# A change to a kernel

A Trainium2 kernel in raw Bass. Each change is traced through the code before it is run; then its result is given, and at the end why.

## The inputs

From the reference program:

~~~python
kernel_name = 'mk_flamingo_gated_d2_seqx_r4_70efb1'
~~~

The reference program's inputs, by name, type and shape:

~~~text
x: float32 [16, 256, 512]
ctx_2048: float32 [16, 256, 512]
g_xattn: float32 [2]
g_ffn: float32 [2]
L0_ffn_gate_w: float32 [2048, 512]
L0_ffn_up_w: float32 [2048, 512]
L0_ffn_down_w: float32 [512, 2048]
L1_xattn_decay: float32 []
L1_xattn_W_in: float32 [512, 512]
L1_xattn_b_in: float32 [512]
L1_xattn_W_out: float32 [512, 512]
L1_xattn_b_out: float32 [512]
L1_xattn_gamma: float32 [512]
L1_xattn_beta: float32 [512]
L1_ffn_gate_up_packed: int32 [2816, 64]
L1_ffn_gate_up_scales: float16 [4, 2816]
L1_ffn_down_packed: int32 [512, 176]
L1_ffn_down_scales: float16 [11, 512]
~~~

## The kernel

This version passes the check below. Parts that the changes do not touch are left out, as marked.

~~~python
from contextlib import ExitStack
import concourse.bass as bass
from concourse import mybir
from concourse.alu_op_type import AluOpType as ALU
F32 = mybir.dt.float32
F32R = mybir.dt.float32r
F16 = mybir.dt.float16
I32 = mybir.dt.int32
ACT = mybir.ActivationFunctionType
AX = mybir.AxisListType
P = 128
LN_EPS = 1e-5
RMS_EPS = 1e-6
BLOCK = 32
# ... lines 15 to 19 left out
def run_pipeline(loop, n_items, unroll, peel, stages):
    most = max(lag for lag, _ in stages)
    start = most + peel
    rounds = max(0, n_items - start) // unroll
    def tick(t, base):
        for lag, body in stages:
            if base is not None:
                body(base + (t - lag), (t - lag) % unroll)
            elif 0 <= t - lag < n_items:
                body(t - lag, (t - lag) % unroll)
    for t in range(start):
        tick(t, None)
    if rounds:
        with loop(0, (rounds - 1) * unroll + 1, unroll) as base:
            for t in range(start, start + unroll):
                tick(t, base)
    for t in range(start + rounds * unroll, n_items + most):
        tick(t, None)
def wait_item(eng, sem, n, back=0, per=1, of=None):
    if isinstance(n, int) and n < back:
        return
    eng.wait_ge(sem, (n - back) * per + (per if of is None else of + 1))
def wait_slot(eng, sem, n, slot, slots, dmas=1):
    eng.wait_ge(sem, (n - slot % slots) * (16 * dmas // slots) + 16 * dmas)
def own_wait(eng, passed):
    eng.sem_inc(passed, 1)
class Memory:
    def __init__(self, nc, ctx):
        self.nc, self.ctx = nc, ctx
    def sbuf(self, name, shape, dtype=F32):
        return self.ctx.enter_context(self.nc.sbuf_tensor(name, shape, dtype))
    def psum(self, name, shape=(P, 512)):
        return self.ctx.enter_context(self.nc.psum_tensor(name, list(shape), F32))
    def sem(self, name):
        return self.ctx.enter_context(self.nc.semaphore(name))
    def sems(self, name, n):
        return [self.sem(f"{name}{i}") for i in range(n)]
# ... lines 57 to 60 left out
def attend(nc, io, shared):
    B, S, D = io["x"].shape
    ST, DB = S // P, D // P
    U = 4
    SCALE = float(D) ** -0.5
    with ExitStack() as ctx:
# ... lines 67 to 81 left out
        bias = m.sbuf("exp_bias", [P, 2, DB])
# ... lines 83 to 96 left out
        summ = m.sbuf("summary_rows", [B, D])
# ... lines 98 to 102 left out
        x_loaded, x_stored = m.sems("x_loaded", U), m.sems("x_stored", U)
# ... lines 104 to 118 left out
        block = ctx.enter_context(nc.Block())
# ... lines 120 to 126 left out
        def _(sp):
# ... lines 128 to 175 left out
        def _(pool):
# ... lines 177 to 180 left out
            pool.affine_select(out=ident[:], in_=ident[:], compare_op=ALU.not_equal, fill=1.0,
                               base=0, pattern=[[-1, P]], channel_multiplier=1).then_inc(const_order, 1)
# ... lines 183 to 204 left out
        def _(act):
# ... lines 206 to 218 left out
            def exps(n, slot):
                h = slot % 2
                wait_item(act, out_ready, n, back=2, per=ST)
                for e in range(DB):
# ... lines 223 to 227 left out
                    act.activation(E[:, e % 2], pS[e][:], ACT.Exp, bias=bias[:, h, e:e + 1], scale=SCALE,
                                   accum_out=zsum[:, h, e:e + 1]).then_inc(exps_ready, 1)
# ... lines 230 to 233 left out
        def _(dve):
# ... lines 235 to 298 left out
            dve.tensor_scalar(bw[:], bin_[:], sumw[:, 0:1], None, ALU.mult).then_inc(states_ready, 1)
            dve.wait_ge(states_psum, 1)
            dve.wait_ge(states_ready, 3)
            for e in range(DB):
                dve.tensor_scalar(states[:, e], pS[e][:, 0:B], bw[:, e:e + 1], None, ALU.add).then_inc(states_ready, 1)
            dve.wait_ge(summary_psum, 1)
            dve.tensor_copy(summ[:], pO[0][0:B, :]).then_inc(summary_ready, 1)
        @block.tensor
        def _(pe):
# ... lines 308 to 314 left out
            def scores(n, slot):
                h = slot % 2
                wait_slot(pe, c_loaded[h], n, slot, 2, dmas=2)
# ... lines 318 to 351 left out
def mx_front(dve, order, first, src, V, M, scale, rinv, ready):
    blocks = src.rearrange("p (k i) -> p k i", i=BLOCK)
    Vb = V.rearrange("p (k i) -> p k i", i=BLOCK)
    dve.tensor_reduce(scale, blocks, AX.X, ALU.max, apply_absolute_value=True).then_inc(order, 1)
    dve.wait_ge(order, first + 1)
    dve.tensor_scalar(scale, scale, 1.0 / FP8_MAX, SCALE_MIN, ALU.mult, ALU.max).then_inc(order, 1)
    dve.wait_ge(order, first + 2)
    dve.reciprocal(rinv, scale).then_inc(order, 1)
    dve.wait_ge(order, first + 3)
    dve.tensor_tensor(Vb, blocks, rinv.unsqueeze(2).to_broadcast([P, 512 // BLOCK, BLOCK]), ALU.mult).then_inc(order, 1)
    dve.wait_ge(order, first + 4)
    dve.tensor_scalar(M.bitcast(I32), V.bitcast(I32), EXPONENT, HALF_BIT, ALU.bitwise_and,
                      ALU.bitwise_or).then_inc(order, 1)
    dve.wait_ge(order, first + 5)
    dve.tensor_scalar(M, M, 1.5 * 2.0 ** -6, 2.0 ** 20, ALU.max, ALU.mult).then_inc(order, 1)
    dve.wait_ge(order, first + 6)
    dve.tensor_tensor(V, V, M, ALU.add).then_inc(ready, 1)
MX_STEPS = 6
def mx_weights(nc, io, shared, W):
    (Gp, Dp) = W
    F, D = io["down_w"].shape[1], io["down_w"].shape[0]
    NG = 2 * F // P
    DT = D // P
    ND = DT * F // 512
    U, KB = 4, 512 // P
    with ExitStack() as ctx:
# ... lines 378 to 381 left out
        scale = m.sbuf("w_scales", [P, 2, 512 // BLOCK])
        rinv = m.sbuf("w_scale_inverses", [P, 512 // BLOCK])
        pT = [m.psum(f"pWT{i}") for i in range(U)]
        w_loaded = m.sems("w_loaded", U)
        w_order, w_front, w_sub, w_deq = m.sem("w_order"), m.sem("w_front"), m.sem("w_sub"), m.sem("w_deq")
        w_turned, w_hi, w_lo = m.sem("w_turned"), m.sem("w_hi"), m.sem("w_lo")
        block = ctx.enter_context(nc.Block())
# ... lines 389 to 400 left out
        def _(sp):
            for first, count, _ in passes:
                def load(n, slot, first=first):
                    wait_item(sp, w_front, n + first, back=U)
                    sp.dma_start(L[:, slot], source(first, n, slot)).then_inc(w_loaded[slot], 16)
                run_pipeline(sp.Fori, count, U, U, [(0, load)])
        @block.vector
        def _(dve):
            for first, count, place in passes:
                def quantise(n, slot, first=first):
                    i, h = n + first, slot % 2
                    wait_slot(dve, w_loaded[slot], i, slot, U)
                    wait_item(dve, w_turned, i, back=2)
                    wait_item(dve, w_deq, i, back=2)
                    mx_front(dve, w_order, i * MX_STEPS, L[:, slot], V[:, h], M[:, h], scale[:, h], rinv[:], w_front)
                def lo(n, slot, first=first, place=place):
                    wait_item(dve, w_hi, n + first)
                    dve.tensor_tensor(place(1, n, slot), pT[slot][:].rearrange("p (k i) -> p k i", i=P),
                                      place(0, n, slot).bitcast(F32), ALU.subtract).then_inc(w_lo, 1)
                run_pipeline(dve.Fori, count, U, 2, [(0, quantise), (2, lo)])
        @block.gpsimd
        def _(pool):
            for first, count, _ in passes:
                def dequantise(n, slot, first=first):
                    i, h = n + first, slot % 2
                    wait_item(pool, w_front, i)
                    pool.tensor_tensor(V[:, h], V[:, h], M[:, h], ALU.subtract).then_inc(w_sub, 1)
                    wait_item(pool, w_sub, i)
                    Vb = V[:, h].rearrange("p (k i) -> p k i", i=BLOCK)
                    pool.tensor_tensor(Vb, Vb, scale[:, h].unsqueeze(2).to_broadcast([P, 512 // BLOCK, BLOCK]),
                                       ALU.mult).then_inc(w_deq, 1)
                run_pipeline(pool.Fori, count, U, 0, [(0, dequantise)])
        @block.tensor
        def _(pe):
            for first, count, _ in passes:
                def turn(n, slot, first=first):
                    i, h = n + first, slot % 2
                    wait_item(pe, w_deq, i)
                    wait_item(pe, w_lo, i, back=U)
                    for k in range(KB):
                        mm = pe.transpose(pT[slot][:, k * P:(k + 1) * P], V[:, h, k * P:(k + 1) * P], shared["ident"][:])
                    mm.then_inc(w_turned, 1)
                run_pipeline(pe.Fori, count, U, U, [(0, turn)])
        @block.scalar
        def _(act):
            for first, count, place in passes:
                def hi(n, slot, first=first, place=place):
                    wait_item(act, w_turned, n + first)
                    act.activation(place(0, n, slot), pT[slot][:].rearrange("p (k i) -> p k i", i=P),
                                   ACT.Copy).then_inc(w_hi, 1)
                run_pipeline(act.Fori, count, U, 0, [(0, hi)])
def mx_ffn(nc, io, shared, W):
    Gp, Dp = W
    F, D = io["down_w"].shape[1], io["down_w"].shape[0]
    T = shared["x1"].shape[0]
    NT, DB, NC, KB = T // P, D // P, F // 512, 512 // P
    U = 4
    with ExitStack() as ctx:
# ... lines 459 to 472 left out
        pY = [m.psum(f"pY{i}") for i in range(2)]
        pH, pX = m.psum("pHT"), m.psum("pXT")
        x_loaded, x_stored = m.sems("x_loaded2", U), m.sems("x_stored2", U)
# ... lines 476 to 483 left out
        block = ctx.enter_context(nc.Block())
# ... lines 485 to 487 left out
        def _(sp):
            def load(n, slot):
                sp.dma_start(X[:, slot], shared["x1"][bass.ds(n * P, P), :]).then_inc(x_loaded[slot], 16)
            def store(n, slot):
                wait_item(sp, y_added, n)
                sp.dma_start(shared["x2"][bass.ds(n * P, P), :], X[:, slot]).then_inc(x_stored[slot], 16)
            for n in range(U):
                load(n, n)
            with sp.Fori(0, NT - 2 * U + 1, U) as base:
                for j in range(U):
                    store(base + j, j)
                    wait_slot(sp, x_stored[j], base + j, j, U)
                    load(base + (j + U), j)
            for j in range(U):
                store(NT - U + j, j)
            for j in range(U):
                wait_slot(sp, x_stored[j], NT - U + j, j, U)
        @block.tensor
        def _(pe):
# ... lines 507 to 512 left out
            def gate_up(n, slot, c):
# ... lines 514 to 535 left out
            def down(n, slot, c):
# ... lines 537 to 544 left out
            stages = []
# ... lines 546 to 553 left out
        def _(act):
            def silu(n, slot, c):
                wait_item(act, gu_ready, n, per=NC, of=c)
                if c < 2:
                    wait_item(act, h_turned, n, back=1, per=NC, of=c + 2)
                else:
                    wait_item(act, h_turned, n, per=NC, of=c - 2)
                act.activation(V[:, c % 2], pG[c % 2][:], ACT.Silu).then_inc(silu_ready, 1)
            def h_part(n, slot, c):
                wait_item(act, h_turned, n, per=NC, of=c)
                if c:
                    wait_item(act, down_done, n, per=NC, of=c - 1)
                else:
                    wait_item(act, down_done, n, back=1, per=NC)
                act.activation(HT[0][:], pH[:].rearrange("p (k i) -> p k i", i=P), ACT.Copy).then_inc(h_hi, 1)
            def x_part(n, slot):
                wait_item(act, x_turned, n)
                wait_item(act, gu_ready, n, back=2, per=NC)
                act.activation(XT[0][:, slot % 2], pX[:].rearrange("p (k i) -> p k i", i=P), ACT.Copy).then_inc(x_hi, 1)
            stages = []
            for c in range(NC):
                stages.append(per_chunk(1, silu, c - 1) if c else per_chunk(2, silu, NC - 1))
                stages.append(per_chunk(2, h_part, c + 1) if c + 1 < NC else per_chunk(1, h_part, 0))
            stages.append((0, x_part))
            run_pipeline(act.Fori, NT, U, 2, stages)
        @block.vector
        def _(dve):
            def norm_stats(n, slot):
                wait_slot(dve, x_loaded[slot], n, slot, U)
# ... lines 583 to 587 left out
            def norm_quantise(n, slot):
                wait_item(dve, rstd_ready, n)
                wait_item(dve, x_turned, n, back=1)
                dve.tensor_scalar(XV[:], X[:, slot], mv[:, 0:1], rstd[:, 0:1], ALU.subtract, ALU.mult).then_inc(normed, 1)
# ... lines 592 to 594 left out
            def hidden(n, slot, c):
                wait_item(dve, silu_ready, n, per=NC, of=c)
                V_ = V[:, c % 2]
                dve.tensor_tensor(V_, V_, pU[c % 2][:], ALU.mult).then_inc(h_ready, 1)
# ... lines 599 to 603 left out
                if c == 2:
                    wait_item(dve, x_sub, n + 1 if not isinstance(n, int) else min(n + 1, NT - 1))
                mx_front(dve, h_order, (n * NC + c) * MX_STEPS, V_, V_, M[:], hscale[:, c % 2], rinv[:], h_front)
            def h_part(n, slot, c):
                wait_item(dve, h_hi, n, per=NC, of=c)
                dve.tensor_tensor(HT[1][:], pH[:].rearrange("p (k i) -> p k i", i=P), HT[0][:].bitcast(F32),
                                  ALU.subtract).then_inc(h_lo, 1)
            def x_part(n, slot):
                wait_item(dve, x_hi, n)
                dve.tensor_tensor(XT[1][:, slot % 2], pX[:].rearrange("p (k i) -> p k i", i=P),
                                  XT[0][:, slot % 2].bitcast(F32), ALU.subtract).then_inc(x_lo, 1)
            def add_y(n, slot):
                wait_item(dve, down_done, n, per=NC)
                dve.scalar_tensor_tensor(out=X[:, slot], in0=pY[slot % 2][:], scalar=shared["gates"][:, 2:3],
                                         in1=X[:, slot], op0=ALU.mult, op1=ALU.add).then_inc(y_added, 1)
            stages = []
            for c in range(NC):
                stages.append(per_chunk(1, hidden, c - 1) if c else per_chunk(2, hidden, NC - 1))
                stages.append(per_chunk(2, h_part, c + 1) if c + 1 < NC else per_chunk(1, h_part, 0))
                if c == 0:
                    stages.append((0, norm_stats))
                if c == 2:
                    stages.append((0, norm_quantise))
            stages.append((2, add_y))
            stages.append((0, x_part))
            run_pipeline(dve.Fori, NT, U, 2, stages)
        @block.gpsimd
        def _(pool):
            def rstd_of(n, slot):
                wait_item(pool, mv_ready, n)
                own_wait(pool, shared["passed_pool"])
                pool.tensor_scalar(veps[:], mv[:, 1:2], LN_EPS, None, ALU.add).then_inc(veps_ready, 1)
                wait_item(pool, veps_ready, n)
                pool.tensor_tensor(rstd[:], veps[:], shared["minus_half"][:, 0:1], ALU.pow).then_inc(rstd_ready, 1)
            def back(front, sub, deq, i, V_, scale):
                Vb = V_.rearrange("p (k i) -> p k i", i=BLOCK)
                pool.wait_ge(front, i + 1)
                pool.tensor_tensor(V_, V_, M[:], ALU.subtract).then_inc(sub, 1)
                pool.wait_ge(sub, i + 1)
                pool.tensor_tensor(Vb, Vb, scale.unsqueeze(2).to_broadcast([P, 512 // BLOCK, BLOCK]),
                                   ALU.mult).then_inc(deq, 1)
            def x_back(n, slot):
                back(x_front, x_sub, x_deq, n, XV[:], xscale[:])
            def h_back(n, slot, c):
                back(h_front, h_sub, h_deq, n * NC + c, V[:, c % 2], hscale[:, c % 2])
            stages = []
            for c in range(NC):
                stages.append(per_chunk(1, h_back, c - 1) if c else per_chunk(2, h_back, NC - 1))
                if c == 0:
                    stages.append((0, rstd_of))
                if c == 2:
                    stages.append((0, x_back))
            run_pipeline(pool.Fori, NT, U, 2, stages)
def mx_layer(nc, io, shared):
    F, D = io["down_w"].shape[1], io["down_w"].shape[0]
    with ExitStack() as ctx:
        m = Memory(nc, ctx)
        W = ([m.sbuf(f"gate_upT_{s}", [P, D // P, 2 * F], F32R) for s in ("hi", "lo")],
# ... lines 662 to 748 stand in the diff
    F = io["fp4_inner"]
    DB, FB = D // P, F // P
    GT = 512 // P
    NG = T // (GT * P)
# ... lines 753 to 777 stand in the diff
        x_turned, x_hi, x_lo = m.sem("x3_turned"), m.sem("x3_hi"), m.sem("x3_lo")
        gu_ready, silu_ready, h_ready = m.sem("gu3_ready"), m.sem("silu3_ready"), m.sem("h3_ready")
        h_hi, h_lo, down_done = m.sem("h3_hi"), m.sem("h3_lo"), m.sem("down3_done")
        squared, meps_ready, rrms_ready, grms_ready = (m.sem(n) for n in ("squared", "meps_r", "rrms_r", "grms_r"))
        y_added = m.sem("y3_added")
        block = ctx.enter_context(nc.Block())
        gates, minus_half = shared["gates"], shared["minus_half"]
# ... lines 785 to 810 stand in the diff
            for j in range(U):
                store(NG - U + j, j)
            for j in range(U):
# ... lines 814 to 819 stand in the diff
            dve.wait_ge(affine_ready, 2)
            def statistics(src, n, k):
                wait_item(dve, normed, n, per=3, of=k - 1) if k else wait_item(dve, normed, n, back=1, per=3)
                for t in range(GT):
                    ins = dve.bn_stats(stats[:, t], src[:, t])
                ins.then_inc(stats_ready, 1)
                wait_item(dve, stats_ready, n, per=3, of=k)
                own_wait(dve, shared["passed_dve"])
                for t in range(GT):
                    ins = dve.bn_aggr(mv[:, t], stats[:, t])
                ins.then_inc(mv_ready, 1)
            def normalise(dst, src, n, k):
                wait_item(dve, rstd_ready, n, per=3, of=k)
                for t in range(GT):
                    ins = dve.tensor_scalar(dst[:, t], src[:, t], mv[:, t, 0:1], rstd[:, t:t + 1], ALU.subtract, ALU.mult)
                ins.then_inc(normed, 1)
            def mix_1(n, slot):
                wait_slot(dve, x_loaded[slot], n, slot, U)
                statistics(X[:, slot], n, 0)
            def mix_2(n, slot):
                wait_item(dve, x_turned, n, back=1, per=GT)
                normalise(Z, X[:, slot], n, 0)
            def mix_3(n, slot):
                wait_item(dve, summed, n)
                statistics(Z, n, 1)
            def mix_4(n, slot):
                normalise(Z, Z, n, 1)
            def mix_5(n, slot):
                wait_item(dve, scaled, n)
                dve.tensor_tensor(Z[:], Z[:], beta[:].unsqueeze(1).to_broadcast([P, GT, D]), ALU.add).then_inc(shifted, 1)
                wait_item(dve, shifted, n)
                dve.tensor_tensor(X[:, slot], X[:, slot], Z[:], ALU.add).then_inc(mixed, 1)
                wait_item(dve, mixed, n)
                statistics(X[:, slot], n, 2)
            def mix_6(n, slot):
                normalise(Z[:].rearrange("p t (g j w) -> p t g w j", g=DB, j=8),
                          X[:, slot].rearrange("p t (g w j) -> p t g w j", g=DB, j=8), n, 2)
            def x_part(n, slot):
                for t in range(GT):
                    wait_item(dve, x_hi, n, per=GT, of=t)
                    use = (slot - 1) % U * USES + FB + t // 2
                    bank = (pG, pU)[t % 2][use % 2]
                    dve.tensor_tensor(XT[1][:, slot, :, t * P:(t + 1) * P], bank[:].rearrange("p (k i) -> p k i", i=P),
                                      XT[0][:, slot, :, t * P:(t + 1) * P].bitcast(F32), ALU.subtract).then_inc(x_lo, 1)
            def hidden(n, slot, b):
                use = slot * USES + b
                h = b % 2
                wait_item(dve, silu_ready, n, per=FB, of=b)
                dve.tensor_tensor(H[:, h], H[:, h], pU[use % 2][:], ALU.mult).then_inc(h_ready, 1)
                wait_item(dve, h_hi, n, per=FB, of=b)
                dve.tensor_tensor(HT[1][:, h], H[:, h], HT[0][:, h].bitcast(F32), ALU.subtract).then_inc(h_lo, 1)
            def add_y(n, slot):
                wait_item(dve, rrms_ready, n)
                dve.tensor_scalar(grms[:], rrms[:], gates[:, 3:4], None, ALU.mult).then_inc(grms_ready, 1)
                wait_item(dve, grms_ready, n)
# ... lines 875 to 886 stand in the diff
            pool.wait_ge(affine_ready, 2)
            def rstd_of(n, slot, k):
                wait_item(pool, mv_ready, n, per=3, of=k)
                own_wait(pool, shared["passed_pool"])
# ... lines 891 to 908 stand in the diff
                own_wait(pool, shared["passed_pool"])
# ... lines 910 to 916 stand in the diff
                use = slot * USES + b
                h = b % 2
                wait_item(act, gu_ready, n, per=FB, of=b)
                if b >= 2:
# ... lines 921 to 926 stand in the diff
                    wait_item(act, down_done, n, per=FB, of=b - 2)
                else:
                    wait_item(act, down_done, n, back=1, per=FB)
                act.activation(HT[0][:, h], H[:, h], ACT.Copy).then_inc(h_hi, 1)
            def x_part(n, slot):
                for t in range(GT):
                    use = (slot - 1) % U * USES + FB + t // 2
                    bank = (pG, pU)[t % 2][use % 2]
                    wait_item(act, x_turned, n, per=GT, of=t)
                    act.activation(XT[0][:, slot, :, t * P:(t + 1) * P], bank[:].rearrange("p (k i) -> p k i", i=P),
                                   ACT.Copy).then_inc(x_hi, 1)
            def squares_of(n, slot):
                wait_item(act, down_done, n, per=FB)
                wait_item(act, meps_ready, n, back=1)
# ... lines 941 to 948 stand in the diff
            def gate_up(n, slot, b):
                use = slot * USES + b
# ... lines 951 to 956 stand in the diff
                    for g in range(DB):
                        mm = split_matmul(pe, bank[:], [gate_w(s, g, b, up) for s in (0, 1)],
                                          [x[:, slot, g] for x in XT], g == 0, g == DB - 1)
                mm.then_inc(gu_ready, 1)
            def down(n, slot, b):
                wait_item(pe, h_hi, n, per=FB, of=b)
                wait_item(pe, h_lo, n, per=FB, of=b)
                for t in range(GT):
                    if b == 0:
                        wait_item(pe, y_added, n, back=1, per=GT, of=t)
                    mm = split_matmul(pe, pY[t][:], [h[:, b % 2, t * P:(t + 1) * P] for h in HT],
                                      [down_w(s, b) for s in (0, 1)], b == 0, b == FB - 1)
                mm.then_inc(down_done, 1)
            def turn(n, slot):
                wait_item(pe, normed, n, per=3)
                for t in range(GT):
                    use = (slot - 1) % U * USES + FB + t // 2
                    bank = (pG, pU)[t % 2][use % 2]
                    if t % 2 == 0:
                        wait_item(pe, h_ready, n, back=1, per=FB, of=FB - 2 + t // 2)
# ... lines 977 to 979 left out
            stages = []
            for b in range(FB):
                stages.append((1, lambda n, slot, b=b: gate_up(n, slot, b)))
                if b:
                    stages.append((1, lambda n, slot, b=b: down(n, slot, b - 1)))
            stages.append((0, turn))
            stages.append((1, lambda n, slot: down(n, slot, FB - 1)))
            run_pipeline(pe.Fori, NG, U, 2, stages)
def fp4_layer(nc, io, shared, out):
    D, F = shared["x2"].shape[1], io["fp4_inner"]
# ... lines 990 to 996 stand in the diff
    T = B * S
    with ExitStack() as ctx:
        m = Memory(nc, ctx)
        shared = {
            "gates": m.sbuf("tanh_gates", [P, 4]), "ident": m.sbuf("identity", [P, P]),
            "minus_half": m.sbuf("minus_half", [P, 4]),
            **{f"passed_{e}": m.sem(f"passed_{e}") for e in ("sp", "dve", "pool")},
            "x1": nc.dram_tensor("x_after_attention", [T, D], F32, kind="Internal").ap(),
            "x2": nc.dram_tensor("x_after_mx_ffn", [T, D], F32, kind="Internal").ap(),
            "summary": nc.dram_tensor("summary", [B, D], F32, kind="Internal").ap(),
        }
        attend(nc, io, shared)
        mx_layer(nc, io, shared)
        fp4_layer(nc, io, shared, out)
def kernel(**inputs):
    import concourse.bacc as bacc
    import numpy as np
    from concourse.bass_utils import run_bass_kernel_spmd
# ... lines 1015 to 1027 stand in the diff
        "g_xattn": a["g_xattn"], "g_ffn": a["g_ffn"],
        "gate_up_w": np.concatenate([a["L0_ffn_gate_w"], a["L0_ffn_up_w"]]), "down_w": a["L0_ffn_down_w"],
        "decay": a["L1_xattn_decay"].reshape(1, 1), "W_inT": a["L1_xattn_W_in"].T, "W_outT": a["L1_xattn_W_out"].T,
        "b_in": a["L1_xattn_b_in"].reshape(D // P, P).T, "b_out": a["L1_xattn_b_out"],
        "gamma": a["L1_xattn_gamma"], "beta": a["L1_xattn_beta"],
        "fp4_packed": np.tile(words, (8, 1)), "fp4_scales": scales,
        "nibble_shifts": np.stack([nibble, 28 - nibble], axis=1),
    }
    arrays = {f"in_{name}": np.ascontiguousarray(value) for name, value in arrays.items()}
    nc = bacc.Bacc("TRN2", target_bir_lowering=False, num_devices=1, dynamic_dma_scratch_size=1024)
    io = {name[3:]: nc.dram_tensor(name, value.shape, mybir.dt.from_np(value.dtype), kind="ExternalInput").ap()
          for name, value in arrays.items()}
    io["fp4_inner"] = F4
    out = nc.dram_tensor("out", a["x"].shape, F32, kind="ExternalOutput").ap()
    build(nc, io, out)
    return run_bass_kernel_spmd(nc, [arrays], core_ids=[0]).results[0]["out"]
~~~

## The check

Each version is built for the chip and then run in the instruction-level simulator with its race detector on. The run must end, and the outputs must be finite and agree with the reference within bounds. A version can fail by a data race, a semaphore race, a deadlock, NaN or inf, wrong values, a read of memory that it has not written, or a refusal by the build. The simulator fills memory that was never written with NaN and refuses most reads of bytes that still belong to an earlier tile.

## Change 1, to the kernel above

~~~diff
--- before.py
+++ after.py
@@ -662,87 +662,6 @@
              [m.sbuf(f"downT_{s}", [P, F // P, D], F32R) for s in ("hi", "lo")])
         mx_weights(nc, io, shared, W)
         mx_ffn(nc, io, shared, W)
-def fp4_weights(nc, io, shared, Wp):
-    total = Wp[0].shape[1]
-    CH = 1408
-    N = total // CH
-    with ExitStack() as ctx:
-        m = Memory(nc, ctx)
-        words = m.sbuf("fp4_words", [P, 2, CH], I32)
-        scales = m.sbuf("fp4_scales", [P, 2, CH], F16)
-        code = m.sbuf("fp4_codes", [P, 2, CH], I32)
-        sign = m.sbuf("fp4_signs", [P, 2, CH], I32)
-        half = m.sbuf("code_by_2", [P, 2, CH])
-        twice = m.sbuf("code_twice_less_8", [P, 2, CH])
-        val = m.sbuf("fp4_values", [P, 2, CH])
-        shift = m.sbuf("nibble_shifts", [P, 2], I32)
-        less_8 = m.sbuf("less_8", [P, 1])
-        shifts_loaded = m.sem("shifts_loaded")
-        words_loaded = m.sems("words_loaded", 2)
-        less_8_ready = m.sem("less_8_ready")
-        code_ready, sign_ready = m.sem("code_ready"), m.sem("sign_ready")
-        act_parts, mid_ready, mag_ready = m.sem("act_parts"), m.sem("mid_ready"), m.sem("mag_ready")
-        scaled, signed = m.sem("scaled"), m.sem("signed")
-        whi_ready, wlo_ready = m.sem("w3_hi_ready"), m.sem("w3_lo_ready")
-        block = ctx.enter_context(nc.Block())
-        def span(n):
-            return bass.ds(n * CH, CH)
-        @block.sync
-        def _(sp):
-            sp.dma_start(shift[:], io["nibble_shifts"]).then_inc(shifts_loaded, 16)
-            def load(n, slot):
-                wait_item(sp, sign_ready, n, back=2)
-                wait_item(sp, scaled, n, back=2)
-                sp.dma_start(words[:, slot], io["fp4_packed"][:, span(n)]).then_inc(words_loaded[slot], 16)
-                sp.dma_start(scales[:, slot], io["fp4_scales"][0:1, span(n)].to_broadcast([P, CH]))\
-                    .then_inc(words_loaded[slot], 16)
-            run_pipeline(sp.Fori, N, 2, 2, [(0, load)])
-        @block.vector
-        def _(dve):
-            dve.memset(less_8[:], -8.0).then_inc(less_8_ready, 1)
-            dve.wait_ge(shifts_loaded, 16)
-            def codes(n, slot):
-                wait_slot(dve, words_loaded[slot], n, slot, 2, dmas=2)
-                wait_item(dve, act_parts, n, back=2, per=2)
-                wait_item(dve, mid_ready, n, back=2)
-                dve.tensor_scalar(code[:, slot], words[:, slot], shift[:, 0:1], 7, ALU.logical_shift_right,
-                                  ALU.bitwise_and).then_inc(code_ready, 1)
-                wait_item(dve, signed, n, back=2)
-                dve.tensor_scalar(sign[:, slot], words[:, slot], shift[:, 1:2], -2147483648, ALU.logical_shift_left,
-                                  ALU.bitwise_and).then_inc(sign_ready, 1)
-            def values(n, slot):
-                wait_item(dve, act_parts, n, per=2)
-                wait_item(dve, wlo_ready, n, back=2)
-                dve.scalar_tensor_tensor(out=half[:, slot], in0=code[:, slot], scalar=2.0, in1=half[:, slot],
-                                         op0=ALU.subtract, op1=ALU.max).then_inc(mid_ready, 1)
-                wait_item(dve, mid_ready, n)
-                dve.tensor_tensor(half[:, slot], half[:, slot], twice[:, slot], ALU.max).then_inc(mag_ready, 1)
-                wait_item(dve, mag_ready, n)
-                dve.tensor_tensor(val[:, slot], half[:, slot], scales[:, slot], ALU.mult).then_inc(scaled, 1)
-                wait_item(dve, scaled, n)
-                dve.tensor_tensor(val[:, slot].bitcast(I32), val[:, slot].bitcast(I32), sign[:, slot],
-                                  ALU.bitwise_xor).then_inc(signed, 1)
-            run_pipeline(dve.Fori, N, 2, 2, [(0, codes), (1, values)])
-        @block.scalar
-        def _(act):
-            act.wait_ge(less_8_ready, 1)
-            def parts(n, slot):
-                wait_item(act, code_ready, n)
-                wait_item(act, scaled, n, back=2)
-                act.activation(half[:, slot], code[:, slot], ACT.Copy, scale=0.5).then_inc(act_parts, 1)
-                act.activation(twice[:, slot], code[:, slot], ACT.Identity, bias=less_8[:, 0:1], scale=2.0)\
-                    .then_inc(act_parts, 1)
-            def hi(n, slot):
-                wait_item(act, signed, n)
-                act.activation(Wp[0][:, span(n)], val[:, slot], ACT.Copy).then_inc(whi_ready, 1)
-            run_pipeline(act.Fori, N, 2, 2, [(0, parts), (1, hi)])
-        @block.gpsimd
-        def _(pool):
-            def lo(n, slot):
-                wait_item(pool, whi_ready, n)
-                pool.tensor_tensor(Wp[1][:, span(n)], val[:, slot], Wp[0][:, span(n)].bitcast(F32), ALU.subtract)\
-                    .then_inc(wlo_ready, 1)
-            run_pipeline(pool.Fori, N, 2, 0, [(0, lo)])
 def fp4_ffn(nc, io, shared, Wp, out):
     B = shared["summary"].shape[0]
     T, D = shared["x2"].shape
@@ -753,25 +672,41 @@
     GB = B // NG
     U = 2
     USES = FB + 2
-    down_at = DB * 2 * F
+    BLOCK_COLS = 2 * DB * P + D
+    CH = 384
+    BCH = BLOCK_COLS // CH
+    AHEAD = 3
     with ExitStack() as ctx:
         m = Memory(nc, ctx)
+        words = m.sbuf("fp4_words", [P, 2, CH], I32)
+        scales = m.sbuf("fp4_scales_bc", [P, 2, CH], F16)
+        code = m.sbuf("fp4_codes", [P, 2, CH], I32)
+        value = m.sbuf("fp4_values", [P, 2, CH])
+        twice = m.sbuf("code_twice_less_8", [P, 2, CH])
+        shift = m.sbuf("nibble_shifts_sb", [P, 2], I32)
+        less_8 = m.sbuf("less_8", [P, 1])
         X = m.sbuf("x_groups", [P, U, GT, D])
         Z = m.sbuf("z_group", [P, GT, D])
-        summ = m.sbuf("summary_bc", [P, U, GB, D])
+        summ = m.sbuf("summary_bc", [P, GB, D])
         gamma, beta = m.sbuf("gamma_bc", [P, D]), m.sbuf("beta_bc", [P, D])
         XT = [m.sbuf(f"x3T_{s}", [P, U, DB, GT * P], F32R) for s in ("hi", "lo")]
         H = m.sbuf("h3", [P, 2, GT * P])
         HT = [m.sbuf(f"h3_{s}", [P, 2, GT * P], F32R) for s in ("hi", "lo")]
         stats, mv = m.sbuf("ln_stats3", [P, GT, 6]), m.sbuf("mean_var3", [P, GT, 2])
         veps, rstd = m.sbuf("var_eps3", [P, GT]), m.sbuf("rstd3", [P, GT])
-        squares, sums = m.sbuf("y_squares", [P, 2, D]), m.sbuf("y_square_sums", [P, GT])
+        sums = m.sbuf("y_square_sums", [P, GT])
         meps, rrms, grms = m.sbuf("mean_square_eps", [P, GT]), m.sbuf("rms_inverse", [P, GT]), m.sbuf("gated_rms", [P, GT])
         pG = [m.psum(f"p3G{i}") for i in range(2)]
         pU = [m.psum(f"p3U{i}") for i in range(2)]
         pY = [m.psum(f"p3Y{i}") for i in range(GT)]
+        shifts_loaded, less_8_ready = m.sem("shifts_loaded"), m.sem("less_8_ready")
+        words_loaded = m.sems("words_loaded", 2)
+        code_ready, sign_ready, act_parts = m.sem("code_ready"), m.sem("sign_ready"), m.sem("act_parts")
+        mid_ready, mag_ready, scaled_w, value_ready = (m.sem(n) for n in ("mid_ready", "mag_ready", "w_scaled", "value_ready"))
+        whi_ready, wlo_ready = m.sem("w3_hi_ready"), m.sem("w3_lo_ready")
         consts_loaded = m.sem("consts3_loaded")
-        x_loaded, s_loaded, stored = m.sems("x3_loaded", U), m.sems("s_loaded", U), m.sems("x3_stored", U)
+        x_loaded, stored = m.sems("x3_loaded", U), m.sems("x3_stored", U)
+        s_loaded = m.sem("s_loaded")
         affine_ready = m.sem("affine_ready")
         stats_ready, mv_ready, veps_ready, rstd_ready = (m.sem(n + "3") for n in ("stats_r", "mv_r", "veps_r", "rstd_r"))
         normed, summed, scaled, shifted, mixed = (m.sem(n + "3") for n in ("normed", "summed", "scaled", "shifted", "mixed"))
@@ -785,26 +720,47 @@
         x_in = shared["x2"].rearrange("(g t p) d -> g p t d", p=P, t=GT)
         x_out = out.rearrange("b (t p) d -> (b t) p d", p=P).rearrange("(g t) p d -> g p t d", t=GT)
         def gate_w(part, g, b, up):
-            at = g * 2 * F + up * F + b * P
+            at = b * BLOCK_COLS + (up * DB + g) * P
             return Wp[part][:, at:at + P]
         def down_w(part, b):
-            return Wp[part][:, down_at + b * D:down_at + (b + 1) * D]
+            return Wp[part][:, (b + 1) * BLOCK_COLS - D:(b + 1) * BLOCK_COLS]
+        def first_group(body, b):
+            def stage(n, slot):
+                if isinstance(n, int) and n == 0 and b < FB:
+                    for i in range(b * BCH, (b + 1) * BCH):
+                        body(i)
+            return stage
         @block.sync
         def _(sp):
             def load(n, slot):
                 sp.dma_start(X[:, slot], x_in[n]).then_inc(x_loaded[slot], 16)
+            def load_summary(n):
+                wait_item(sp, summed, n, back=1)
                 for b in range(GB):
-                    sp.dma_start(summ[:, slot, b], shared["summary"][bass.ds(n * GB + b, 1), :].to_broadcast([P, D]))\
-                        .then_inc(s_loaded[slot], 16)
+                    sp.dma_start(summ[:, b], shared["summary"][bass.ds(n * GB + b, 1), :].to_broadcast([P, D]))\
+                        .then_inc(s_loaded, 16)
+            def load_words(i):
+                if i >= 2:
+                    wait_item(sp, value_ready, i - 2)
+                sp.dma_start(words[:, i % 2], io["fp4_packed"][:, i * CH:(i + 1) * CH]).then_inc(words_loaded[i % 2], 16)
+                sp.dma_start(scales[:, i % 2], io["fp4_scales"][0:1, i * CH:(i + 1) * CH].to_broadcast([P, CH]))\
+                    .then_inc(words_loaded[i % 2], 16)
             def store(n, slot):
                 wait_item(sp, y_added, n, per=GT)
                 sp.dma_start(x_out[n], X[:, slot]).then_inc(stored[slot], 16)
             sp.dma_start(gamma[:], io["gamma"].rearrange("(a n) -> a n", a=1).to_broadcast([P, D])).then_inc(consts_loaded, 16)
             sp.dma_start(beta[:], io["beta"].rearrange("(a n) -> a n", a=1).to_broadcast([P, D])).then_inc(consts_loaded, 16)
+            sp.dma_start(shift[:], io["nibble_shifts"]).then_inc(shifts_loaded, 16)
             load(0, 0)
-            load(1, 1)
+            load_summary(0)
+            for i in range(FB * BCH):
+                load_words(i)
+                if i == AHEAD * BCH:
+                    load(1, 1)
+                    load_summary(1)
             with sp.Fori(0, NG - 2 * U + 1, U) as base:
                 for j in range(U):
+                    load_summary(base + (j + 2))
                     store(base + j, j)
                     wait_slot(sp, stored[j], base + j, j, U)
                     load(base + (j + U), j)
@@ -814,6 +770,37 @@
                 wait_slot(sp, stored[j], NG - U + j, j, U)
         @block.vector
         def _(dve):
+            dve.memset(less_8[:], -8.0).then_inc(less_8_ready, 1)
+            dve.wait_ge(shifts_loaded, 16)
+            def codes(i):
+                h = i % 2
+                wait_slot(dve, words_loaded[h], i, i, 2, dmas=2)
+                wait_item(dve, act_parts, i, back=2, per=2)
+                wait_item(dve, mid_ready, i, back=2)
+                dve.tensor_scalar(code[:, h], words[:, h], shift[:, 0:1], 7, ALU.logical_shift_right,
+                                  ALU.bitwise_and).then_inc(code_ready, 1)
+                wait_item(dve, code_ready, i)
+                dve.tensor_scalar(words[:, h], words[:, h], shift[:, 1:2], -2147483648, ALU.logical_shift_left,
+                                  ALU.bitwise_and).then_inc(sign_ready, 1)
+            def values(i):
+                h = i % 2
+                wait_item(dve, act_parts, i, per=2)
+                dve.scalar_tensor_tensor(out=value[:, h], in0=code[:, h], scalar=2.0, in1=value[:, h],
+                                         op0=ALU.subtract, op1=ALU.max).then_inc(mid_ready, 1)
+                wait_item(dve, mid_ready, i)
+                dve.tensor_tensor(value[:, h], value[:, h], twice[:, h], ALU.max).then_inc(mag_ready, 1)
+                wait_item(dve, mag_ready, i)
+                dve.tensor_tensor(value[:, h], value[:, h], scales[:, h], ALU.mult).then_inc(scaled_w, 1)
+                wait_item(dve, scaled_w, i)
+                wait_item(dve, sign_ready, i)
+                dve.tensor_tensor(value[:, h].bitcast(I32), value[:, h].bitcast(I32), words[:, h],
+                                  ALU.bitwise_xor).then_inc(value_ready, 1)
+            def weights(i):
+                if i == 0:
+                    codes(0)
+                if i + 1 < FB * BCH:
+                    codes(i + 1)
+                values(i)
             dve.wait_ge(consts_loaded, 32)
             dve.tensor_scalar(gamma[:], gamma[:], gates[:, 1:2], None, ALU.mult).then_inc(affine_ready, 1)
             dve.tensor_scalar(beta[:], beta[:], gates[:, 1:2], None, ALU.mult).then_inc(affine_ready, 1)
@@ -875,12 +862,16 @@
                 for t in range(GT):
                     dve.scalar_tensor_tensor(out=X[:, slot, t], in0=pY[t][:], scalar=grms[:, t:t + 1], in1=X[:, slot, t],
                                              op0=ALU.mult, op1=ALU.add).then_inc(y_added, 1)
-            between = {1: (0, mix_1), 2: (0, mix_2), 4: (0, mix_3), 5: (0, mix_4), 7: (0, mix_5), 8: (0, mix_6)}
+            between = {1: mix_1, 2: mix_2, 4: mix_3, 5: mix_4, 7: mix_5, 8: mix_6}
+            early = {2: 0, 4: 1, 7: 2}
             stages = []
             for b in range(FB):
+                stages.append((1, first_group(weights, b + AHEAD)))
                 stages.append((1, lambda n, slot, b=b: hidden(n, slot, b)))
                 if b in between:
-                    stages.append(between[b])
+                    stages.append((0, between[b]))
+                if b in early:
+                    stages.append((0, first_group(weights, early[b])))
             run_pipeline(dve.Fori, NG, U, 2, stages + [(0, x_part), (1, add_y)])
         @block.gpsimd
         def _(pool):
@@ -891,18 +882,20 @@
                 pool.tensor_scalar(veps[:], mv[:, :, 1], LN_EPS, None, ALU.add).then_inc(veps_ready, 1)
                 wait_item(pool, veps_ready, n, per=3, of=k)
                 pool.tensor_tensor(rstd[:], veps[:], minus_half[:], ALU.pow).then_inc(rstd_ready, 1)
-            def mix(n, slot):
+            def mix_1(n, slot):
                 rstd_of(n, slot, 0)
                 wait_item(pool, normed, n, per=3, of=0)
-                wait_slot(pool, s_loaded[slot], n, slot, U, dmas=GB)
+                pool.wait_ge(s_loaded, n * (16 * GB) + 16 * GB)
                 Zb = Z[:].rearrange("p (b t) d -> p b t d", b=GB)
                 for b in range(GB):
                     ins = pool.tensor_tensor(Zb[:, b], Zb[:, b],
-                                             summ[:, slot, b].unsqueeze(1).to_broadcast([P, GT // GB, D]), ALU.add)
+                                             summ[:, b].unsqueeze(1).to_broadcast([P, GT // GB, D]), ALU.add)
                 ins.then_inc(summed, 1)
+            def mix_2(n, slot):
                 rstd_of(n, slot, 1)
                 wait_item(pool, normed, n, per=3, of=1)
                 pool.tensor_tensor(Z[:], Z[:], gamma[:].unsqueeze(1).to_broadcast([P, GT, D]), ALU.mult).then_inc(scaled, 1)
+            def mix_3(n, slot):
                 rstd_of(n, slot, 2)
             def rms(n, slot):
                 wait_item(pool, squared, n, per=GT)
@@ -910,7 +903,16 @@
                 pool.tensor_scalar(meps[:], sums[:], 1.0 / D, RMS_EPS, ALU.mult, ALU.add).then_inc(meps_ready, 1)
                 wait_item(pool, meps_ready, n)
                 pool.tensor_tensor(rrms[:], meps[:], minus_half[:], ALU.pow).then_inc(rrms_ready, 1)
-            run_pipeline(pool.Fori, NG, U, 2, [(0, mix), (1, rms)])
+            def w_lo(i):
+                wait_item(pool, whi_ready, i)
+                pool.tensor_tensor(Wp[1][:, i * CH:(i + 1) * CH], value[:, i % 2], Wp[0][:, i * CH:(i + 1) * CH].bitcast(F32),
+                                   ALU.subtract).then_inc(wlo_ready, 1)
+            stages = [(0, mix_1), (0, first_group(w_lo, 0)), (0, mix_2), (0, first_group(w_lo, 1)), (0, mix_3),
+                      (0, first_group(w_lo, 2))]
+            stages = [(1, first_group(w_lo, b + AHEAD)) for b in range(2)] + stages[:1] + \
+                     [(1, first_group(w_lo, b + AHEAD)) for b in range(2, 5)] + stages[1:3] + \
+                     [(1, first_group(w_lo, b + AHEAD)) for b in range(5, FB)] + stages[3:]
+            run_pipeline(pool.Fori, NG, U, 2, stages + [(1, rms)])
         @block.scalar
         def _(act):
             def silu(n, slot, b):
@@ -921,6 +923,7 @@
                     wait_item(act, h_lo, n, per=FB, of=b - 2)
                 else:
                     wait_item(act, h_lo, n, back=1, per=FB)
+                    wait_item(act, squared, n, back=1, per=GT)
                 act.activation(H[:, h], pG[use % 2][:], ACT.Silu).then_inc(silu_ready, 1)
                 wait_item(act, h_ready, n, per=FB, of=b)
                 if b >= 2:
@@ -941,8 +944,27 @@
                 for t in range(GT):
                     if t >= 2:
                         wait_item(act, squared, n, per=GT, of=t - 2)
-                    act.activation(squares[:, t % 2], pY[t][:], ACT.Square, accum_out=sums[:, t:t + 1]).then_inc(squared, 1)
-            stages = [(1, lambda n, slot, b=b: silu(n, slot, b)) for b in range(FB)]
+                    act.activation(H[:, t % 2], pY[t][:], ACT.Square, accum_out=sums[:, t:t + 1]).then_inc(squared, 1)
+            def code_parts(i):
+                h = i % 2
+                wait_item(act, code_ready, i)
+                wait_item(act, wlo_ready, i, back=2)
+                wait_item(act, mag_ready, i, back=2)
+                act.activation(value[:, h], code[:, h], ACT.Copy, scale=0.5).then_inc(act_parts, 1)
+                act.activation(twice[:, h], code[:, h], ACT.Identity, bias=less_8[:, 0:1], scale=2.0)\
+                    .then_inc(act_parts, 1)
+            def w_hi(i):
+                if i == 0:
+                    code_parts(0)
+                if i + 1 < FB * BCH:
+                    code_parts(i + 1)
+                wait_item(act, value_ready, i)
+                act.activation(Wp[0][:, i * CH:(i + 1) * CH], value[:, i % 2], ACT.Copy).then_inc(whi_ready, 1)
+            act.wait_ge(less_8_ready, 1)
+            stages = [(0, first_group(w_hi, b)) for b in range(AHEAD)]
+            for b in range(FB):
+                stages.append((1, first_group(w_hi, b + AHEAD)))
+                stages.append((1, lambda n, slot, b=b: silu(n, slot, b)))
             run_pipeline(act.Fori, NG, U, 2, stages + [(0, x_part), (1, squares_of)])
         @block.tensor
         def _(pe):
@@ -951,6 +973,9 @@
                 if b == 0:
                     wait_item(pe, x_hi, n, per=GT)
                     wait_item(pe, x_lo, n, per=GT)
+                if isinstance(n, int) and n == 0:
+                    wait_item(pe, whi_ready, b, per=BCH)
+                    wait_item(pe, wlo_ready, b, per=BCH)
                 if b >= 2:
                     wait_item(pe, h_ready, n, per=FB, of=b - 2)
                 for bank, up in ((pG[use % 2], 0), (pU[use % 2], 1)):
@@ -990,7 +1015,6 @@
     with ExitStack() as ctx:
         m = Memory(nc, ctx)
         Wp = [m.sbuf(f"fp4_w_{s}", [P, (D // P) * 2 * F + (F // P) * D], F32R) for s in ("hi", "lo")]
-        fp4_weights(nc, io, shared, Wp)
         fp4_ffn(nc, io, shared, Wp, out)
 def build(nc, io, out, debug=None):
     B, S, D = io["x"].shape
@@ -1015,13 +1039,11 @@
     a = {name: np.asarray(value) for name, value in inputs.items()}
     D = a["x"].shape[-1]
     F4 = a["L1_ffn_down_packed"].shape[1] * 8
-    gate_up = a["L1_ffn_gate_up_packed"].T.reshape(D // P, 16, 2 * F4)
-    down = a["L1_ffn_down_packed"].T.reshape(F4 // P, 16, D)
-    order = (np.arange(2 * F4).reshape(-1, 16, 8)).transpose(0, 2, 1).reshape(-1)
-    words = np.concatenate([gate_up[:, :, order].transpose(1, 0, 2).reshape(16, -1),
-                            down.transpose(1, 0, 2).reshape(16, -1)], axis=1)
-    scales = np.concatenate([a["L1_ffn_gate_up_scales"][:, order].reshape(1, -1),
-                             a["L1_ffn_down_scales"].reshape(1, -1)], axis=1)
+    gate_up = a["L1_ffn_gate_up_packed"].reshape(2, F4 // P, 16, 8, D // P, 16).transpose(5, 1, 0, 4, 3, 2)
+    gate_up_scales = a["L1_ffn_gate_up_scales"].reshape(D // P, 2, F4 // P, 16, 8).transpose(2, 1, 0, 4, 3)
+    down = a["L1_ffn_down_packed"].T.reshape(F4 // P, 16, D).transpose(1, 0, 2)
+    words = np.concatenate([gate_up.reshape(16, F4 // P, -1), down], axis=2).reshape(16, -1)
+    scales = np.concatenate([gate_up_scales.reshape(F4 // P, -1), a["L1_ffn_down_scales"]], axis=1).reshape(1, -1)
     nibble = 4 * (np.arange(P, dtype=np.int32) // 16)
     arrays = {
         "x": a["x"], "ctx": a["ctx_2048"], "ctxT": a["ctx_2048"].transpose(0, 2, 1),
~~~

### Trace

1. Hunks in order.
 - `fp4_weights` is removed, with its block, semaphores and 1408-column buffers.
 - `fp4_ffn` gains `words`, `scales`, `code`, `value`, `twice`, `shift`, `less_8`, and `CH = 384`, `BCH`, `AHEAD = 3`. `summ` loses its slot dimension, `squares` goes, and weight semaphores are added.
 - `gate_w` and `down_w` use block-major columns. `first_group` runs weight work only for integer n == 0.
 - SP: loads words and loads summaries through the single `s_loaded`.
 - DVE: `codes`, `values`, `weights`, and a new stage list with `early`.
 - Pool: `mix` is split into three, `w_lo` is added, and the stages are reordered.
 - ACT: `code_parts` and `w_hi` are added, squares go into `H`, and `silu` gains a `squared` wait.
 - PE: `gate_up` waits for weights when n is 0.
 - The call of `fp4_weights` is dropped, and host packing is rewritten.

2. Sizes. In the fp4 `x_part`, a 512-wide bank rearranged with i=P gives 4 blocks to match `XT`'s DB, so DB = 4 and D = 512. `BLOCK_COLS` = 2·4·128 + 512 = 1536, so BCH = 1536/384 = 4. Group b covers chunks 4b to 4b+3. The old total, 12F, had to be a multiple of 1408, and `between` needs FB ≥ 9. FB = 11 fits: 16896 columns and 44 chunks.

3. Is there space? In bytes per partition: Wp 135168; words, code, value and twice 4·3072 = 12288; scales 1536; X 16384; Z 8192; gamma and beta 4096; XT 32768; H 4096; HT 8192. That is 222720. `summ` is GB·2048. The old version held 135168+16384+8192+4096+32768+4096+8192+4096 = 212992 plus `summ` at GB·4096, so GB = 4 would already reach 229376 before the small tensors; GB ≤ 2 follows. With GB = 2 the new sum is 226816. Small tensors are 96+32+6·16+8+4 = 236, and shared ones are 512+16+16 = 544, giving 227596. The Trainium skill gives 224 KiB active, 229376; less the kernel's 1024-byte scratch setting that is 228352. It fits by several hundred bytes, and padding the small tensors to 32 bytes would still leave a few hundred. PSUM is 2+2+4 = 8 banks, unchanged.

4. Removed waits. The old block's end ordered `Wp` before use. Now PE has `wait_item(pe, whi_ready, b, per=BCH)` and the `wlo_ready` twin: for b = 0 each needs 4, so chunks 0..3 are complete. `first_group` needs n == 0 as an integer. Lag 0 gives t = 0 and lag 1 gives t = 1, both inside the peeled start of 3 ticks. That closes.

5. Buffer reuse for the first chunks. `load_words(2)` waits `value_ready` 1, after the last reads of `words[0]` and `scales[0]`. `codes(2)` waits `act_parts` 2 and `mid_ready` 1, the readers of `code[0]`. `code_parts(2)` overwrites `value[0]` and `twice[0]` after `wlo_ready` 1 and `mag_ready` 1. The ACT read of `value[0]` precedes through `whi_ready`, on which `w_lo` waits. No race appears here. The price is that ACT cannot prepare chunk i before Pool has finished `w_lo(i-2)`.

6. That dependency now has to fit each engine's order at tick t = 0, where only lag-0 stages run.
 - DVE: `mix_1`, `mix_2`, group 0 (`early[2]`), `mix_3`, group 1 (`early[4]`), `mix_4` (b = 5), `mix_5`, group 2 (`early[7]`), `mix_6`, `x_part`.
 - Pool: the initial list is mix_1, g0, mix_2, g1, mix_3, g2. The slices `stages[:1]`, `stages[1:3]`, `stages[3:]` keep that order; the inserted stages have lag 1 and do not run at t = 0.
 - ACT: groups 0, 1, 2, then `x_part`.

7. Group 0 by hand. DVE `mix_2` raises `normed` to 1. Pool `mix_1` then waits `s_loaded` (sent before the words) and adds, raising `summed` to 1. DVE `weights(0)` issues `codes(0)`, `codes(1)` and waits for `act_parts` 2; ACT `code_parts(0)` supplies it. ACT `code_parts(2)` and `code_parts(3)` need `wlo_ready` 1 and 2, which Pool's group 0 supplies. DVE ends group 0 with `codes(4)` and `values(3)`. Pool runs `w_lo(3)`, so `wlo_ready` = 4, and enters `mix_2`.

8. Does Pool get through `mix_2` in time for group 1? DVE `mix_3` finds `summed` at 1 and raises `mv_ready` to 2, so `rstd_of(n, slot, 1)` completes. Next comes `wait_item(pool, normed, n, per=3, of=1)`, requiring `normed` ≥ 2. The second `normed` increment is `normalise(Z, Z, n, 1)` in `mix_4`. On DVE that stands after group 1.

9. Group 1 by hand, with Pool held and `wlo_ready` = 4.
 - `weights(4)`: `codes(5)`, then `values(4)`; `code_parts(4)` needed `wlo_ready` 3, present. It passes.
 - ACT `w_hi(4)`: `code_parts(5)` needs `wlo_ready` 4, present; then chunk 4's `whi_ready` goes to 5.
 - `weights(5)`: `codes(6)`, then `values(5)` with `act_parts` 12, present.
 - ACT `w_hi(5)`: `code_parts(6)` executes `wait_item(act, wlo_ready, i, back=2)`, which needs (6−2)+1 = 5. The value is 4.
 - `weights(6)`: `codes(7)` needs `act_parts` 12 and `mid_ready` 6, both present, and words 7, sent after `value_ready` 6. `values(6)` then waits `act_parts` ≥ 14; it is 12.

10. Can anything else raise `wlo_ready` to 5? Its only increment is in `w_lo`, and `w_lo(4)` opens Pool group 1, behind `mix_2`. Can `normed` reach 2 otherwise? It is incremented only in `normalise`, and DVE is held at `values(6)`. The cycle is DVE `values(6)` → ACT `code_parts(6)` → Pool `w_lo(4)` → Pool `mix_2` → DVE `mix_4`. The Trainium skill calls the ScalarE, VectorE and GpSimdE queues strict FIFO, so a blocked wait cannot be passed by later work. Every schedule reaches this.

11. Remaining places, briefly. SP's `load_summary(1)` waits `summed` 1 after words 12, and DVE's group 2 needs at most `codes(12)`, so that order is sound. The squares in `H` are guarded by `h_lo`-ordered work, `down_done` and the new `squared` wait. In the packing, `gate_up` runs (up, g, j, w) per block, agreeing with `(up * DB + g) * P`. No earlier failure is seen there.

12. Weighing. The space margin is thin but positive. The wait cycle at chunk 6 of the first group is certain, independent of timing, and comes before any output. The forecast is a hang, with DVE, ACT and Pool each holding one of the others.

Verdict before the run: it deadlocks (chance of passing: 3 in 100).

### Result

The version deadlocked.

~~~text
DeadlockException: Deadlock detected!
simulate(): machine quiescent with 45 timeline(s) still parked — deadlock:
  core 0 I-6625: parked on SemWait { wait: SyncWait { sync_type: semaphore, id: 199, ant_name: Some("value_ready"), wait_mode: sem_ge_imm, wait_value: Some(7), wait_reg: None }, receive_overhead_ns: 0 }
  core 0 I-6956: parked on SemWait { wait: SyncWait { sync_type: semaphore, id: 195, ant_name: Some("act_parts"), wait_mode: sem_ge_imm, wait_value: Some(14), wait_reg: None }, receive_overhead_ns: 7 }
  core 0 I-8314: parked on SemWait { wait: SyncWait { sync_type: semaphore, id: 213, ant_name: Some("normed3"), wait_mode: sem_ge_imm, wait_value: Some(2), wait_reg: None }, receive_overhead_ns: 35 }
  core 0 I-8621: parked on SemWait { wait: SyncWait { sync_type: semaphore, id: 201, ant_name: Some("w3_lo_ready"), wait_mode: sem_ge_imm, wait_value: Some(5), wait_reg: None }, receive_overhead_ns: 4 }
[cut]
~~~

## Trying a fix

Steps 8 to 10 found it: `act_parts` 14, `w3_lo_ready` 5 and `normed3` 2 form their cycle; `value_ready` 7 is `load_words(8)`; the message is cut. Pool must run each group before a `normed` wait that DVE satisfies after that group. Groups 5 and 8 repeat the slip at t = 1.

~~~diff
--- before.py
+++ after.py
@@ -908,9 +908,9 @@
                 pool.tensor_tensor(Wp[1][:, i * CH:(i + 1) * CH], value[:, i % 2], Wp[0][:, i * CH:(i + 1) * CH].bitcast(F32),
                                    ALU.subtract).then_inc(wlo_ready, 1)
-            stages = [(0, mix_1), (0, first_group(w_lo, 0)), (0, mix_2), (0, first_group(w_lo, 1)), (0, mix_3),
+            stages = [(0, mix_1), (0, first_group(w_lo, 0)), (0, first_group(w_lo, 1)), (0, mix_2), (0, mix_3),
                       (0, first_group(w_lo, 2))]
-            stages = [(1, first_group(w_lo, b + AHEAD)) for b in range(2)] + stages[:1] + \
-                     [(1, first_group(w_lo, b + AHEAD)) for b in range(2, 5)] + stages[1:3] + \
-                     [(1, first_group(w_lo, b + AHEAD)) for b in range(5, FB)] + stages[3:]
+            stages = [(1, first_group(w_lo, b + AHEAD)) for b in range(3)] + stages[:1] + \
+                     [(1, first_group(w_lo, b + AHEAD)) for b in range(3, 6)] + stages[1:4] + \
+                     [(1, first_group(w_lo, b + AHEAD)) for b in range(6, FB)] + stages[4:]
             run_pipeline(pool.Fori, NG, U, 2, stages + [(1, rms)])
         @block.scalar
~~~

At t = 0 Pool runs groups 0 and 1, then `mix_2`, matching DVE's group 1 before `mix_4`. At t = 1 it runs groups 3 to 5, `mix_1`, groups 6 to 8, `mix_2`, groups 9 and 10, `mix_3`; DVE reaches `mix_2` after group 5 and `mix_4` after group 8. Every group then precedes the wait that needs it. No buffer or count changes. The remaining risk is a race or wrong values that the hang hid, which the printed code does not show. Chance of passing: 86 in 100.

The patched version passed the check.

The run confirms that the stage order ends the deadlock and that no race or wrong value was hidden behind it; the patched version was not run on a chip. It cures the fault: no wait, count or buffer changes, and the interleaving stays. On Pool, all of `mix_2` now follows group 1, and at t = 1 `mix_1` and `mix_2` follow groups 5 and 8. Those two moves were not tested alone.

## Why change 1 failed

The rule comes from the code: each engine meets its waits in program order, and the Trainium skill calls the VectorE, ScalarE and GpSimdE queues strict FIFO. Two in-order lists that hand work to each other must place it in compatible order. Before the change the weights had their own block, finished before `fp4_ffn` began, so no weight wait stood among the mixing stages.

A chip would hang too, since no engine can raise the missing counts.

The trace in hindsight. The forecast was right, and steps 8 to 10 decided it. Step 2 inferred FB = 11, and step 3 GB ≤ 2, from the passing code; the cycle needs only BCH = 4, the two slots and the stage order. The result confirms that the build accepted the version, so the thin space margin of step 3 did not refuse it. The trace stopped at the first tick and never looked at the two later cycles, Pool `mix_1` against DVE group 5 and Pool `mix_2` against DVE group 8. They follow from the printed lists, and the patched version does not have them; no run showed either alone.

To carry over. When work with a two-slot handshake is interleaved into several engines' in-order stage lists, compare the lists pairwise at each peeled tick: a stage that waits for another engine's later stage must not stand before more of the handshake work that the other engine does first than the slots can absorb. Here two chunks of group 1 passed with Pool held, and the third could not.
